# A change to a kernel

A Trainium2 kernel in raw Bass. Each change is traced through the code before it is run; then its result is given, and at the end why.

## The inputs

From the reference program:

~~~python
kernel_name = 'mk_gnn_preln_d4_gnn_r8_2ea745'
~~~

The reference program's inputs, by name, type and shape:

~~~text
x: float32 [12500, 64]
src: int32 [212500]
dst: int32 [212500]
edge_attr_64: float32 [212500, 64]
edge_attr_8: float32 [212500, 8]
edge_type_8: int32 [212500]
L0_gnn_W1: float32 [128, 128]
L0_gnn_b1: float32 [128]
L0_gnn_W2: float32 [128, 128]
L0_gnn_b2: float32 [128]
L0_gnn_W3: float32 [128, 64]
L0_gnn_b3: float32 [64]
L1_gnn_edge_matrix: float32 [8, 4096]
L1_gnn_w_ih: float32 [192, 64]
L1_gnn_w_hh: float32 [192, 64]
L1_gnn_b_ih: float32 [192]
L1_gnn_b_hh: float32 [192]
L2_gnn_pp_W1: float32 [64, 64]
L2_gnn_pp_b1: float32 [64]
L2_gnn_pp_W2: float32 [64, 64]
L2_gnn_pp_b2: float32 [64]
L2_gnn_pi_W1: float32 [128, 64]
L2_gnn_pi_b1: float32 [64]
L2_gnn_pi_W2: float32 [64, 64]
L2_gnn_pi_b2: float32 [64]
L2_gnn_pi_W3: float32 [64, 512]
L2_gnn_ii_W1: float32 [64, 64]
L2_gnn_ii_b1: float32 [64]
L2_gnn_ii_W2: float32 [64, 64]
L2_gnn_ii_b2: float32 [64]
L3_gnn_W1_l: float32 [64, 128]
L3_gnn_b1: float32 [128]
L3_gnn_W1_r: float32 [64, 128]
L3_gnn_W2_l: float32 [128, 64]
L3_gnn_b2: float32 [64]
L3_gnn_W2_r: float32 [128, 64]
~~~

## The kernel

This version passes the check below. Parts that the changes do not touch are left out, as marked.

~~~python
import concourse.bass as bass
from concourse import mybir
from contextlib import ExitStack
F32 = mybir.dt.float32
I32 = mybir.dt.int32
BF16 = mybir.dt.bfloat16
ALU = mybir.AluOpType
ACT = mybir.ActivationFunctionType
AX = mybir.AxisListType
P128 = 128
D = 64
H = 128
NT = 8
NBAS = 8
CE = 512
TL = CE // P128
W = 64
RING = 4
GN = 512
GB = GN // P128
EPS = 1e-5
CLIP = 40.0
def build_gnn(nc, t, out, n_nodes, chunks, np_nodes):
    NP, CH = np_nodes, chunks
    ITERS = CH // RING
    NB = NP // P128
    NG = NP // GN
    PASSES = -(-n_nodes // W)
    assert CH % RING == 0 and ITERS >= 3 and NG % 2 == 0 and NP >= n_nodes + W
    ctx = ExitStack()
    with ctx:
        def sb(name, shape, dt=F32):
            return ctx.enter_context(nc.sbuf_tensor(name, shape, dt))
        def sem(name):
            return ctx.enter_context(nc.semaphore(name))
        def dram(name, shape, dt=F32):
            return nc.dram_tensor(name, shape, dt, kind="Internal").ap()
# ... lines 38 to 61 left out
        ident = sb("ident", [P128, P128])
# ... lines 63 to 68 left out
        IS_BAD, IS_FIT, STEP, AT, TMP = (slice(n, n + 1) for n in range(5))
        mov = sb("mov", [P128, RING, CE])
        win = sb("win", [P128, RING, H])
        outs = sb("outs", [P128, GB, GN])
        gat, sel = (outs[:, 2 * n:2 * n + 2, :].rearrange("p a (b k c) -> p (a b) k c", b=2, k=TL) for n in range(2))
        idx = sb("idx", [P128, RING, TL], I32)
        bas = sb("bas", [3 * NBAS, RING, CE], BF16)
        moved = sb("moved", [H, 2, W])
        pair = sb("pair", [3 * NBAS, 4, P128], BF16)
        ring_mem = scr if NB * D >= 11 * CE else sb("ring_mem", [P128, 11 * CE])
        def ring2(n):
            return ring_mem[:, 2 * n * CE:2 * (n + 1) * CE].rearrange("p (s e) -> p s e", s=2)
        soft1, hid1, soft2, hid2 = (ring2(n) for n in range(4))
        zed = ring_mem[:, 0:8 * CE].rearrange("p (s j e) -> p s j e", s=2, j=4)
        inter = ring2(4)
        tan = ring_mem[:, 10 * CE:11 * CE].rearrange("p (s k c) -> p s k c", s=2, k=TL)
# ... lines 85 to 102 left out
        w_bas = sb("w_bas", [P128, 4, D])
# ... lines 104 to 118 left out
        KPB = NBAS * CH * CE // P128
        PW = max(w for w in range(32, KPB + 1, 32) if KPB % w == 0 and 2 * w <= NB * D and 3 * (w // 2) <= NB * D)
        NPIECE = KPB // PW
        h_flat = h[:, :, :].rearrange("p b c -> p (b c)")
        piece = [h_flat[:, n * PW:(n + 1) * PW] for n in range(2)]
        piece_parts = [scr[:, n * PW // 2:(n + 1) * PW // 2].bitcast(BF16) for n in range(3)]
        ps = ctx.enter_context(nc.psum_tensor("ps", [P128, 8 * 512], F32))
        def bank(n):
            return ps[:, n * 512:(n + 1) * 512]
        loaded = sem("loaded")
        consts = sem("consts")
        flagged = sem("flagged")
        counted = sem("counted")
        folding = sem("folding")
        folded = sem("folded")
        bias_split = sem("bias_split")
# ... lines 135 to 162 left out
        agg_done = sem("agg_done")
        agg_added = sem("agg_added")
# ... lines 165 to 171 left out
        hid2_ready = sem("hid2_ready")
        hid_summed = sem("hid_summed")
        hid_moved = sem("hid_moved")
        inter_done = sem("inter_done")
        inter_moved = sem("inter_moved")
        bas_spread = sem("bas_spread")
        z_done = sem("z_done")
        pre_done = sem("pre_done")
        tanh_done = sem("tanh_done")
        def done(g, it, u, back=0):
            return g + it * RING + (u + 1 + RING - back)
        def done_of(n, g, it, u, step, back=0):
            return g * n + it * (RING * n) + (u * n + step + 1 + RING * n - back)
        LOOPS = ["T0", "A0", "T1", "A1", "T2", "A2", "A3", "A4"]
        ADDS = {
# ... lines 187 to 194 left out
        START = dict(settled=8)
        STORES = dict(T0=(2, 1), T1=(4, 1), T2=(2, 2), A3=(2, 1), A4=(2, 1))
        def at(name, loop, grp, n=0, back=0):
            before = START.get(name, 0) + sum(ADDS[name][k] * NG for k in LOOPS[:LOOPS.index(loop)])
            return grp * ADDS[name][loop] + (before - back * ADDS[name][loop] + n + 1)
        def end(name, loop):
            return at(name, loop, NG - 1, ADDS[name][loop] - 1)
        def stores_by(loop, buf):
            total = 1
            for k in LOOPS[:LOOPS.index(loop)] if loop else LOOPS:
                if k in STORES and buf < STORES[k][0]:
                    total += (NG // 2 if STORES[k][0] == 2 else NG) * STORES[k][1]
            return 16 * total
        def wait_stores(eng, loop):
            for n in range(GB):
                eng.wait_ge(stored[n], stores_by(loop, n))
        AFTER = ["A0", "A1", "A2", "A3", "A4"]
        GATHER = {1: 0, 2: 1, 3: 2, 4: 3}
        WINDOW = {0: 0, 2: 1}
        def passes_of(eng):
            eng.wait_ge(counted, 1)
            return eng.value_load(passes_i[0:1, 0:1], min_val=1, max_val=PASSES)
        def bases_of(kind, c):
            return nc.values_load_multi_w_load_instructions(
                base_i[0:1, bass.ds(c, RING)], engines=[kind], min_val=0, max_val=NP - W,
                skip_runtime_bounds_check_because="the starts are clamped when they are computed")[1]
        def chunk_loop(eng, stages, kind=None, base_lag=0):
            last = max(lag for lag, _ in stages)
            peel = max(1, -(-last // RING))
            def starts(it):
                return bases_of(kind, (it - base_lag // RING) * RING) if kind else None
            def step(it, u, which, bases):
                for lag, stage in which:
                    stage(it + (u - lag) // RING, (u - lag) % RING, bases)
            for it in range(peel):
                bases = starts(it) if it * RING >= base_lag else None
                for u in range(RING):
                    step(it, u, [x_ for x_ in stages if it * RING + u >= x_[0]], bases)
            with eng.Fori(peel, ITERS) as it:
                bases = starts(it)
                for u in range(RING):
                    step(it, u, stages, bases)
            for n in range(last):
                if n % RING == 0:
                    bases = starts(ITERS + n // RING)
                step(ITERS + n // RING, n % RING, [x_ for x_ in stages if n < x_[0]], bases)
        INT = I32
        LOADS = [
# ... lines 243 to 260 left out
        ALL_LOADED = 16 * len(LOADS)
        N_CONSTS = 19
        block = ctx.enter_context(nc.Block())
        @block.sync
        def _(sp):
            for dst, src in LOADS:
                sp.dma_start(dst, src).then_inc(loaded, 16)
            for u in range(RING):
                sp.dma_start(win[0:D, u, :], t["L0_W1"][D:2 * D, :]).then_inc(stored[u], 16)
            for n in range(NPIECE + 1):
                if n < NPIECE:
# ... lines 272 to 284 left out
            P = passes_of(sp)
            def store_groups(loop, tables, width):
                with sp.Fori(0, NG // 2) as i:
                    for s in range(2):
                        sp.wait_ge(settled, at("settled", loop, i * 2 + s))
                        rows = outs[:, s, 0:GB * width * len(tables)].rearrange("p (k c) -> p k c", k=GB)
                        for n, table in enumerate(tables):
                            sp.dma_start(
                                table[bass.ds((i * 2 + s) * GN, GN), :].rearrange("(k p) c -> p k c", p=P128),
                                rows[:, :, n * width:(n + 1) * width]).then_inc(stored[s], 16)
            def windows(e, rows, table, width, extra, used):
                wait_stores(sp, AFTER[e])
                with sp.Fori(0, P) as p:
                    gp = sp.snap(p * CH)
                    sp.wait_ge(windowed, P * e + p + 1)
                    sp.sem_inc(sp_turn, 1)
                    with sp.Fori(0, ITERS) as it:
                        base = bases_of(mybir.EngineType.SP, it * RING)
                        for u in range(RING):
                            used(gp, it, u)
                            sp.sem_inc(sp_turn, 1)
                            for dst, src in extra:
                                sp.dma_start(dst[:, u, :], src[:, bass.ds((it * RING + u) * CE, CE)]) \
                                  .then_inc(win_loaded[u], 16)
                            sp.dma_start(mov[rows, u, :].bitcast(I32),
                                         t["dst_row"][:, bass.ds((it * RING + u) * CE, CE)].to_broadcast([D, CE])) \
                              .then_inc(win_loaded[u], 16)
                            sp.dma_start(win[rows, u, 0:width], table[bass.ds(base[u], W), :]) \
                              .then_inc(win_loaded[u], 16)
            def used0(g, it, u):
                sp.wait_ge(mm1_done, done(g, it, u, RING))
            def used2(g, it, u):
                sp.wait_ge(inter_done, done(g, it, u, RING))
                sp.sem_inc(sp_turn, 1)
                sp.wait_ge(bas_spread, done_of(4, g, it, u, 3, 4 * RING))
            store_groups("T0", [tab_g], H)
            windows(0, slice(D, P128), tab_g, H, [(mov[0:D], t["ea64_T"])], used0)
            with sp.Fori(0, NG) as j:
                for k in range(GB):
                    sp.wait_ge(settled, at("settled", "T1", j, k))
                    sp.dma_start(
# ... lines 326 to 336 left out
        def _(pool):
            made = [0]
            def const(ins):
                made[0] += 1
                ins.then_inc(consts, 1)
                pool.wait_ge(consts, made[0])
# ... lines 343 to 364 left out
            P = passes_of(pool)
            pool.wait_ge(normed, 5)
            nc.gpsimd.tensor_tensor(x[:, :, :], x[:, :, :], h[:, :, :], ALU.add).then_inc(residual, 1)
            def clear_acc(loop):
                pool.wait_ge(staged, end("staged", loop))
                nc.gpsimd.memset(acc[0:D, :], 0.0).then_inc(cleared, 1)
            def gather(e, table, free):
                with pool.Fori(0, P) as p:
# ... lines 373 to 375 left out
                    def stage(it, u, _):
                        pool.wait_ge(idx_ready, done(g, it, u))
                        if free is agg_done:
                            pool.wait_ge(agg_done, done(ga, it, u, RING))
                        else:
                            pool.wait_ge(inter_done, done(gi, it, u, RING))
                        pool.sem_inc(pool_turn, 1)
                        for k in range(TL):
                            nc.gpsimd.indirect_dma_start(
                                out=gat[:, u, k, :], out_offset=None, in_=table,
                                in_offset=bass.IndirectOffsetOnAxis(ap=idx[:, u, k:k + 1], axis=0),
                            ).then_inc(gathered[u], 16)
# ... lines 388 to 398 left out
            wait_stores(pool, "A4")
            gather(4, tab_q, agg_done)
        @block.vector
        def _(dve):
            for s_, n in ((settled, START["settled"]), (idx_ready, RING), (selT_built, RING), (sel_built, RING),
                          (agg_added, RING), (clipped1, RING), (hid1_ready, RING), (clipped2, RING),
                          (hid2_ready, RING), (z_done, 4 * RING)):
                dve.sem_inc(s_, n)
            steps = [0]
            def order(ins):
                steps[0] += 1
                ins.then_inc(dve_order, 1)
                dve.wait_ge(dve_order, steps[0])
# ... lines 412 to 434 left out
            P = passes_of(dve)
# ... lines 436 to 459 left out
            def norm(n):
                order(nc.vector.tensor_reduce(out=mean[:, :], in_=x[:, :, :], axis=AX.X, op=ALU.add))
                order(nc.vector.tensor_scalar(mean[:, :], mean[:, :], 1.0 / D, None, ALU.mult))
                nc.vector.tensor_tensor(h[:, :, :], x[:, :, :], mean[:, :].unsqueeze(2).to_broadcast(wide),
                                        ALU.subtract).then_inc(normed, 1)
                dve.wait_ge(normed, 5 * n + 2)
                nc.vector.tensor_reduce(out=rstd[:, :], in_=scr_nb, axis=AX.X, op=ALU.add).then_inc(normed, 1)
                dve.wait_ge(normed, 5 * n + 4)
                order(nc.vector.reciprocal(rstd[:, :], rstd[:, :]))
                nc.vector.scalar_tensor_tensor(out=h[:, :, :], in0=h[:, :, :], scalar=0.0,
                                               in1=rstd[:, :].unsqueeze(2).to_broadcast(wide),
                                               op0=ALU.max, op1=ALU.mult).then_inc(normed, 1)
            def set_windows(e, p):
                w0 = dve.snap((P * e + p) * 4)
                if e > 0:
                    dve.wait_ge(window_order, w0)
                nc.vector.tensor_scalar(base_f[:, :], first_f[:, :], flag[:, IS_FIT], flag[:, AT], ALU.mult, ALU.add) \
                    .then_inc(window_order, 1)
                dve.wait_ge(window_order, w0 + 1)
                nc.vector.tensor_scalar(base_f[:, :], base_f[:, :], 0.0, float(NP - W), ALU.max, ALU.min) \
                    .then_inc(window_order, 1)
                dve.wait_ge(window_order, w0 + 2)
                nc.vector.tensor_copy(base_i[0:1, :], base_f[0:1, :])
                nc.vector.tensor_scalar(node_of[:, :], base_f[:, :], lane_w[:, 0:1], None, ALU.add)
                nc.vector.tensor_tensor(by_chunk[0], by_chunk[1],
                                        base_f[:, :].unsqueeze(2).to_broadcast([P128, CH, TL]), ALU.subtract) \
                    .then_inc(window_order, 1)
                nc.vector.tensor_tensor(flag[:, AT], flag[:, AT], flag[:, STEP], ALU.add).then_inc(window_order, 1)
                dve.wait_ge(window_order, w0 + 4)
                dve.sem_inc(windowed, 1)
            def edge_phase(e, make):
                order(nc.vector.memset(flag[:, AT], 0.0))
                dve.wait_ge(cleared, e + 1)
                wait_stores(dve, AFTER[e])
                with dve.Fori(0, P) as p:
                    set_windows(e, p)
                    chunk_loop(dve, make(p), mybir.EngineType.DVE, ADD_LAG[e])
            ADD_LAG = {0: 8, 1: 4, 2: 8, 3: 4, 4: 4}
            def add_stage(e, p, rows, banks):
                ga = dve.snap((P * e + p) * CH)
                def stage(it, u, base):
                    dve.wait_ge(agg_done, done(ga, it, u))
                    dve.wait_ge(agg_added, done(ga, it, u, 1))
                    into = acc[0:rows, bass.ds(base[u], W)]
                    nc.vector.tensor_tensor(into, into, bank(banks[u % len(banks)])[0:rows, 0:W], ALU.add) \
                        .then_inc(agg_added, 1)
                return stage
            def sel_stage(e, p):
                ga = dve.snap((P * e + p) * CH)
                def stage(it, u, _):
                    dve.wait_ge(agg_done, done(ga, it, u, RING))
                    at_ = rel[:, bass.ds((it * RING + u) * TL, TL)]
                    nc.vector.tensor_tensor(sel[:, u, :, :], at_.unsqueeze(2).to_broadcast([P128, TL, W]),
                                            iota_w[:, :].unsqueeze(1).to_broadcast([P128, TL, W]), ALU.is_equal) \
                        .then_inc(sel_built, 1)
                return stage
            def selT_stage(e, p, rows, n_loads):
                gw = dve.snap((P * WINDOW[e] + p) * ITERS)
                def stage(it, u, _):
                    dve.wait_ge(win_loaded[u], (gw + it) * (16 * n_loads) + 16 * n_loads)
                    nc.vector.tensor_scalar(mov[rows, u, :], mov[rows, u, :].bitcast(I32),
                                            node_of[rows, bass.ds(it * RING + u, 1)], None, ALU.is_equal) \
                        .then_inc(selT_built, 1)
                return stage
            def idx_stage(e, p, numbers):
                g = dve.snap(p * CH if e == 2 else (P * e + p) * CH)
                def stage(it, u, _):
                    dve.wait_ge(inter_done if e == 2 else agg_done, done(g, it, u, RING))
                    nc.vector.tensor_scalar(idx[:, u, :], numbers[:, bass.ds((it * RING + u) * TL, TL)], 0.0, None,
                                            ALU.add).then_inc(idx_ready, 1)
                return stage
            def edge_mlp(p):
                g = dve.snap(p * CH)
                def soft(ready, softened, used, clip_src, soft_buf, hid_buf, bank0):
                    def stage(it, u, _):
                        dve.wait_ge(softened, done_of(2, g, it, u, 1))
                        dve.wait_ge(used, done(g, it, u, 2))
                        nc.vector.tensor_tensor(hid_buf[:, u % 2, :], bank(bank0 + u % 2), soft_buf[:, u % 2, :],
                                                ALU.max).then_inc(ready, 1)
                    return stage
                def clip(made, ready, clipped, soft_buf, bank0):
                    def stage(it, u, _):
                        dve.wait_ge(made, done(g, it, u))
                        dve.wait_ge(ready, done(g, it, u, 2))
                        nc.vector.tensor_scalar(soft_buf[:, u % 2, :], bank(bank0 + u % 2), CLIP, None, ALU.min) \
                            .then_inc(clipped, 1)
                    return stage
                return [(3, soft(hid1_ready, softened1, mm2_done, None, soft1, hid1, 0)),
                        (5, soft(hid2_ready, softened2, hid_summed, None, soft2, hid2, 2)),
                        (2, clip(mm1_done, hid1_ready, clipped1, soft1, 0)),
                        (4, clip(mm2_done, hid2_ready, clipped2, soft2, 2)),
                        (0, selT_stage(0, p, slice(D, P128), 3)),
                        (4, sel_stage(0, p)),
                        (8, add_stage(0, p, D + 1, (6, 7)))]
            def interaction(p):
                g = dve.snap(p * CH)
                def z_stage(it, u, _):
                    dve.wait_ge(inter_moved, done(g, it, u))
                    dve.wait_ge(pre_done, done(g, it, u, 2))
                    for j in range(4):
                        dve.wait_ge(bas_spread, done_of(4, g, it, u, j))
                        nc.vector.tensor_tensor(zed[:, u % 2, j, :], bank(2 + j % 2), inter[:, u % 2, :],
                                                ALU.mult).then_inc(z_done, 1)
                return [(0, idx_stage(2, p, src_i)),
                        (2, selT_stage(2, p, slice(0, D), 3)),
                        (4, z_stage),
                        (5, sel_stage(2, p)),
                        (8, add_stage(2, p, D, (6, 7)))]
            def plain(e, numbers):
                return lambda p: [(0, idx_stage(e, p, numbers)), (2, sel_stage(e, p)),
                                  (4, add_stage(e, p, D, (4, 5, 6, 7)))]
            def node_loop(loop, body, n_steps=1):
                with dve.Fori(0, NG // 2) as i:
                    for n in range(n_steps):
                        for s in range(2):
                            body(n, i * 2 + s, s, i)
            def free_outs(loop, i, buf):
                dve.wait_ge(stored[buf], i * (16 * STORES[loop][1]) + stores_by(loop, buf))
            def blocks(j):
                return bass.ds(j * GB, GB)
            norm(0)
            def t0(n, j, s, i):
                dve.wait_ge(formed, at("formed", "T0", j))
                free_outs("T0", i, s)
                nc.vector.tensor_copy(outs[:, s, :], bank(2 + s)).then_inc(settled, 1)
# ... lines 585 to 587 left out
            def a0(n, j, s, i):
                dve.wait_ge(turned, at("turned", "A0", j))
                v = bank(s).rearrange("p (k c) -> p k c", k=GB)
                nc.vector.tensor_scalar(cnt[:, blocks(j)], v[:, :, D], 1.0, None, ALU.max).then_inc(mixed, 1)
                nc.vector.tensor_tensor(x[:, blocks(j), :], x[:, blocks(j), :], v[:, :, 0:D], ALU.add) \
                    .then_inc(settled, 1)
# ... lines 594 to 604 left out
            def a1(n, j, s, i):
# ... lines 606 to 610 left out
                if n == 1:
                    dve.wait_ge(mixed, at("mixed", "A1", j - s, s))
                    nc.vector.tensor_tensor(cand[:, s], cand[:, s], v[:, :, 2 * D:3 * D], ALU.add).then_inc(mixed, 1)
                if n == 2:
                    dve.wait_ge(shaped, at("shaped", "A1", j - s, 2 + s))
# ... lines 616 to 620 left out
                if n == 4:
                    dve.wait_ge(mixed, at("mixed", "A1", j - s, 6 + s))
                    nc.vector.tensor_tensor(delta[:, s], delta[:, s], cand[:, s], ALU.add).then_inc(mixed, 1)
                if n == 5:
                    dve.wait_ge(mixed, at("mixed", "A1", j - s, 8 + s))
# ... lines 626 to 630 left out
            def t2(n, j, s, i):
                dve.wait_ge(formed, at("formed", "T2", j - s, 2 + s))
                free_outs("T2", i, s)
                nc.vector.tensor_copy(outs[:, s, :], bank(2 + s)).then_inc(settled, 1)
            node_loop("T2", t2)
            edge_phase(2, interaction)
            def a2(n, j, s, i):
                dve.wait_ge(formed, at("formed", "A2", j))
                v = bank(2 + s)[:, 0:GB * D].rearrange("p (k c) -> p k c", k=GB)
                nc.vector.tensor_tensor(x[:, blocks(j), :], x[:, blocks(j), :], v, ALU.add).then_inc(settled, 1)
# ... lines 641 to 661 left out
            def a4(n, j, s, i):
                dve.wait_ge(turned, at("turned", "A4", j))
                free_outs("A4", i, s)
                for k in range(GB):
                    ins = nc.vector.scalar_tensor_tensor(
                        out=outs[:, s, k * D:(k + 1) * D], in0=bank(s)[:, k * D:(k + 1) * D],
                        scalar=cnt[:, bass.ds(j * GB + k, 1)], in1=x[:, j * GB + k, :],
                        op0=ALU.mult, op1=ALU.add)
                ins.then_inc(settled, 1)
            node_loop("A4", a4)
        @block.scalar
        def _(act):
# ... lines 674 to 676 left out
            P = passes_of(act)
            def norm(n):
                act.preload_act_table_set("sqrt_and_others")
                act.wait_ge(normed, 5 * n + 1)
                nc.scalar.activation(scr[:, :], h_flat, ACT.Square).then_inc(normed, 1)
                act.wait_ge(normed, 5 * n + 3)
                nc.scalar.activation(rstd[:, :], rstd[:, :], ACT.Sqrt, scale=1.0 / D, bias=eps_c[:, 0:1]) \
                    .then_inc(normed, 1)
                act.wait_ge(normed, 5 * n + 5)
            def node_loop(steps):
                with act.Fori(0, NG // 2) as i:
                    for step in steps:
                        for s in range(2):
                            step(i * 2 + s, s)
            def stage(loop, rows, with_h):
                def step(j, s):
                    n = ADDS["settled"][loop] - 1
                    act.wait_ge(settled, at("settled", loop, j, n, back=2))
                    act.sem_inc(act_turn, 1)
                    if rows:
                        ins = nc.scalar.activation(stage_a[0:rows, s, :], acc[0:rows, bass.ds(j * GN, GN)], ACT.Copy)
                    if with_h:
                        ins = nc.scalar.activation(stage_h[:, s], h[:, bass.ds(j * GB, GB), :], ACT.Copy)
                    ins.then_inc(staged, 1)
                return step
            def lift_h(loop):
                def step(j, s):
                    n = ADDS["turned"][loop]
                    act.wait_ge(turned, at("turned", loop, j - s, s))
                    nc.scalar.activation(hT[0:D, s, :], bank(s)[0:D, :], ACT.Copy).then_inc(lifted, 1)
                return step
            def sums_ready(e):
                act.wait_ge(agg_added, P * ((e + 1) * CH) + RING)
            norm(0)
            node_loop([stage("T0", 0, True), lift_h("T0")])
            act.preload_act_table_set("natural_log_exp_and_others")
            with act.Fori(0, P) as p:
                g = act.snap(p * CH)
                def soften(clipped, softened, buf):
                    def stage_(it, u, _):
                        act.wait_ge(clipped, done(g, it, u))
                        nc.scalar.activation(buf[:, u % 2, :], buf[:, u % 2, :], ACT.Exp).then_inc(softened, 1)
                        act.wait_ge(softened, done_of(2, g, it, u, 0))
                        nc.scalar.activation(buf[:, u % 2, :], buf[:, u % 2, :], ACT.Ln, bias=1.0).then_inc(softened, 1)
                    return stage_
                def move(it, u, _):
                    act.wait_ge(hid_summed, done(g, it, u))
                    act.wait_ge(agg_done, done(g, it, u, 2))
                    nc.scalar.activation(moved[:, u % 2, :], bank(4 + u % 2)[:, 0:W], ACT.Copy).then_inc(hid_moved, 1)
                chunk_loop(act, [(2, soften(clipped1, softened1, soft1)), (4, soften(clipped2, softened2, soft2)),
                                 (5, move)])
# ... lines 728 to 733 left out
            def sigmoid(j, s):
                act.wait_ge(formed, at("formed", "A1", j))
                v = ps[:, (2 + 2 * s) * 512:(4 + 2 * s) * 512].rearrange("p (k c) -> p k c", k=GB)
                nc.scalar.activation(gates[:, s], v[:, :, 0:2 * D], ACT.Sigmoid).then_inc(shaped, 1)
            def tanh(j, s):
                act.wait_ge(mixed, at("mixed", "A1", j - s, 2 + s))
                nc.scalar.activation(cand[:, s], cand[:, s], ACT.Tanh).then_inc(shaped, 1)
            node_loop([stage("A1", D, True), lift_h("A1"), sigmoid, tanh])
            norm(2)
            act.preload_act_table_set("exp_and_others")
            def tanh_pp(j, s):
                act.wait_ge(formed, at("formed", "T2", j - s, s))
                nc.scalar.activation(tT[0:D, s, :], bank(4 + s)[0:D, :], ACT.Tanh).then_inc(shaped, 1)
            node_loop([stage("T2", 0, True), lift_h("T2"), tanh_pp])
            with act.Fori(0, P) as p:
                g = act.snap(p * CH)
                ga = act.snap((P * 2 + p) * CH)
                def move_inter(it, u, _):
                    act.wait_ge(inter_done, done(g, it, u))
                    act.wait_ge(z_done, done_of(4, g, it, u, 3, 2 * 4))
                    nc.scalar.activation(inter[0:D, u % 2, :], bank(u % 2)[0:D, :], ACT.Copy)
                    nc.scalar.activation(inter[D:P128, u % 2, :], bank(u % 2)[0:D, :], ACT.Copy) \
                        .then_inc(inter_moved, 1)
                def tanh_ii(it, u, _):
                    act.wait_ge(pre_done, done(g, it, u))
                    act.wait_ge(agg_done, done(ga, it, u, 2))
                    nc.scalar.activation(tan[:, u % 2], bank(4 + u % 2)[:, 0:TL * D].rearrange("p (k c) -> p k c", k=TL),
                                         ACT.Tanh).then_inc(tanh_done, 1)
                chunk_loop(act, [(3, move_inter), (6, tanh_ii)])
            sums_ready(2)
            node_loop([stage("A2", D + 1, False)])
            norm(3)
            sums_ready(3)
            def own_part(j, s):
                act.wait_ge(formed, at("formed", "A3", j - s, s))
                nc.scalar.activation(self_part[:, s, :], bank(4 + s), ACT.Copy).then_inc(shaped, 1)
            def relu(j, s):
                act.wait_ge(mixed, at("mixed", "A3", j))
                nc.scalar.activation(hidn[:, s, :], hidn[:, s, :], ACT.Relu).then_inc(shaped, 1)
            def lift_hid(j, s):
                act.wait_ge(turned, at("turned", "A3", j - s, 2 + s))
                nc.scalar.activation(tT[:, s, :], bank(s), ACT.Copy).then_inc(lifted, 1)
            node_loop([stage("A3", D, True), lift_h("A3"), own_part, relu, lift_hid])
            sums_ready(4)
            node_loop([stage("A4", D, False)])
        @block.tensor
        def _(pe):
            for s_, n in ((agg_done, RING), (mm1_done, RING), (mm2_done, RING), (hid_summed, RING),
                          (inter_done, RING), (bas_spread, 4 * RING), (pre_done, RING)):
                pe.sem_inc(s_, n)
            mm = nc.tensor.matmul
            pe.wait_ge(loaded, ALL_LOADED)
            pe.wait_ge(consts, N_CONSTS)
            mm(bank(0)[0:D, 0:D], r_w1aT, r_w2, start=True, stop=True)
            mm(bank(0)[0:D, D:2 * D], r_w1bT, r_w2, start=True, stop=True).then_inc(folding, 1)
# ... lines 789 to 798 left out
            P = passes_of(pe)
            def node_loop(steps):
                with pe.Fori(0, NG // 2) as i:
                    for step in steps:
                        for s in range(2):
                            step(i * 2 + s, s)
            def turn_h(loop):
                def step(j, s):
                    pe.wait_ge(staged, at("staged", loop, j))
                    pe.sem_inc(pe_turn, 1)
                    for k in range(GB):
                        last = nc.tensor.transpose(bank(s)[0:D, k * P128:(k + 1) * P128], stage_h[:, s, k, :], ident[:, :])
                    last.then_inc(turned, 1)
                return step
            def turn_acc(loop, rows, step_cols):
                def step(j, s):
                    pe.wait_ge(staged, at("staged", loop, j))
                    pe.sem_inc(pe_turn, 1)
                    for k in range(GB):
                        last = nc.tensor.transpose(bank(s)[:, k * step_cols:k * step_cols + rows],
                                                   stage_a[0:rows, s, k * P128:(k + 1) * P128], ident[0:rows, 0:rows])
                    last.then_inc(turned, 1)
                return step
            def sum_stage(e, p, width, values, n_values, banks, summed=agg_done):
                ga = pe.snap((P * e + p) * CH)
                def stage(it, u, _):
                    n_values(it, u)
                    pe.wait_ge(sel_built, done(ga, it, u))
                    if summed is agg_done:
                        pe.wait_ge(agg_added, done(ga, it, u, len(banks)))
                    for k in range(TL):
                        last = mm(bank(banks[u % len(banks)])[0:width, 0:W], values(u)[:, k, :], sel[:, u, k, :],
                                  start=k == 0, stop=k == TL - 1)
                    last.then_inc(summed, 1)
                return stage
            def rows_g(j, s):
                pe.wait_ge(lifted, at("lifted", "T0", j))
                for k in range(GB):
                    last = mm(bank(2 + s)[:, k * H:(k + 1) * H], hT[:, s, k * P128:(k + 1) * P128], w_l0n[:, :],
                              start=True, stop=True)
                last.then_inc(formed, 1)
            node_loop([turn_h("T0"), rows_g])
            with pe.Fori(0, P) as p:
                g = pe.snap(p * CH)
                def hid2_here(it, u):
                    pe.wait_ge(hid2_ready, done(g, it, u))
                def mm2(it, u, _):
                    pe.wait_ge(hid1_ready, done(g, it, u))
                    pe.wait_ge(hid2_ready, done(g, it, u, 2))
                    out_ = bank(2 + u % 2).rearrange("p (k c) -> p k c", k=TL)
                    mm(out_, ones_b[:, :], bpart[:, 0:H].unsqueeze(1).to_broadcast([3, TL, H]), start=True, stop=False)
                    for k in range(TL):
                        last = mm(out_[:, k, :], hid1[:, u % 2, k * P128:(k + 1) * P128], w_l0m[:, :],
                                  start=False, stop=k == TL - 1)
                    last.then_inc(mm2_done, 1)
                def mm1(it, u, _):
                    pe.wait_ge(selT_built, done(g, it, u))
                    pe.wait_ge(hid1_ready, done(g, it, u, 2))
                    mm(bank(u % 2), win[:, u, :], mov[:, u, :], start=True, stop=True).then_inc(mm1_done, 1)
                def to_acc(it, u, _):
                    pe.wait_ge(hid_moved, done(g, it, u))
                    pe.wait_ge(agg_added, done(g, it, u, 2))
                    out_ = bank(6 + u % 2)[0:D + 1, 0:W]
                    for k in range(TL):
                        mm(out_, b_l0o[:, :], sel[:, u, k, :], start=k == 0, stop=False)
                    mm(out_, w_l0o[:, :], moved[:, u % 2, :], start=False, stop=True).then_inc(agg_done, 1)
                chunk_loop(pe, [
                    (5, sum_stage(0, p, H, lambda u: hid2[:, u % 2, :].rearrange("p (k c) -> p k c", k=TL),
                                  hid2_here, (4, 5), hid_summed)),
                    (3, mm2), (1, mm1), (6, to_acc)])
            node_loop([turn_acc("A0", D + 1, P128)])
            def gathered_here(e, p):
                gg = pe.snap((P * GATHER[e] + p) * ITERS)
                return lambda it, u: pe.wait_ge(gathered[u], (gg + it) * (16 * TL) + 16 * TL)
            def plain(e):
                with pe.Fori(0, P) as p:
                    chunk_loop(pe, [(0, sum_stage(e, p, D, lambda u: gat[:, u], gathered_here(e, p), (4, 5, 6, 7)))])
            def rows_msg(j, s):
                pe.wait_ge(lifted, at("lifted", "T1", j))
                for k in range(GB):
                    pe.wait_ge(settled, at("settled", "T1", j, k, back=1))
                    mm(bank(2 + k), hT[0:D, s, k * P128:(k + 1) * P128], w_typ[:, :], start=True, stop=True) \
                        .then_inc(formed, 1)
            node_loop([turn_h("T1"), rows_msg])
            plain(1)
            def gru(j, s):
                pe.wait_ge(lifted, at("lifted", "A1", j))
                for k in range(GB):
                    out_ = ps[:, (2 + 2 * s) * 512 + k * 4 * D:(2 + 2 * s) * 512 + (k + 1) * 4 * D]
                    mm(out_, stage_a[0:D, s, k * P128:(k + 1) * P128], w_ih[:, :], start=True, stop=False)
                    last = mm(out_, hT[:, s, k * P128:(k + 1) * P128], w_hh[:, :], start=False, stop=True)
                last.then_inc(formed, 1)
            node_loop([turn_h("A1"), gru])
            def pp1(j, s):
                pe.wait_ge(lifted, at("lifted", "T2", j))
                mm(bank(4 + s)[0:D, :], w_pp1[:, :], hT[:, s, :], start=True, stop=True).then_inc(formed, 1)
            def rows_uv(j, s):
                pe.wait_ge(shaped, at("shaped", "T2", j))
                for k in range(GB):
                    last = mm(bank(2 + s)[:, k * H:(k + 1) * H], tT[0:D + 1, s, k * P128:(k + 1) * P128], w_uv[:, :],
                              start=True, stop=True)
                last.then_inc(formed, 1)
            node_loop([turn_h("T2"), pp1, rows_uv])
            with pe.Fori(0, P) as p:
                g = pe.snap(p * CH)
                here = gathered_here(2, p)
                def inter_stage(it, u, _):
                    pe.wait_ge(selT_built, done(g + P * CH, it, u))
                    here(it, u)
                    pe.wait_ge(inter_moved, done(g, it, u, 2))
                    for k in range(TL):
                        cols = slice(k * P128, (k + 1) * P128)
                        mm(bank(u % 2)[0:D, cols], gat[:, u, k, :], ident[:, :], start=True, stop=False)
                        last = mm(bank(u % 2)[0:D, cols], win[0:D, u, 0:D], mov[0:D, u, cols], start=False, stop=True)
                    last.then_inc(inter_done, 1)
                def spread(it, u, j):
                    pe.wait_ge(z_done, done_of(4, g, it, u, j, 2))
                    mm(bank(2 + j % 2), pair[:, j, :], bas[:, u, :], start=True, stop=True).then_inc(bas_spread, 1)
                def weigh(it, u, j):
                    out_ = bank(4 + u % 2)[:, 0:TL * D].rearrange("p (k c) -> p k c", k=TL)
                    if j == 0:
                        pe.wait_ge(tanh_done, done(g, it, u, 2))
                        mm(out_, ones_b[:, :], bpart[:, H:H + D].unsqueeze(1).to_broadcast([3, TL, D]),
                           start=True, stop=False)
                    pe.wait_ge(z_done, done_of(4, g, it, u, j))
                    for k in range(TL):
                        last = mm(out_[:, k, :], zed[:, u % 2, j, k * P128:(k + 1) * P128], w_bas[:, j, :],
                                  start=False, stop=j == 3 and k == TL - 1)
                    if j == 3:
                        last.then_inc(pre_done, 1)
                def tan_here(it, u):
                    pe.wait_ge(tanh_done, done(g, it, u))
                chunk_loop(pe, [
                    (3, inter_stage),
                    (4, lambda it, u, _: (spread(it, u, 0), spread(it, u, 1))),
                    (5, lambda it, u, _: weigh(it, u, 0)), (4, lambda it, u, _: spread(it, u, 2)),
                    (5, lambda it, u, _: weigh(it, u, 1)), (4, lambda it, u, _: spread(it, u, 3)),
                    (5, lambda it, u, _: (weigh(it, u, 2), weigh(it, u, 3))),
                    (7, sum_stage(2, p, D, lambda u: tan[:, u % 2], tan_here, (6, 7)))])
            def result2(j, s):
                pe.wait_ge(staged, at("staged", "A2", j))
                for k in range(GB):
                    last = mm(bank(2 + s)[:, k * D:(k + 1) * D], stage_a[0:D + 1, s, k * P128:(k + 1) * P128],
                              w_ii2[:, :], start=True, stop=True)
                last.then_inc(formed, 1)
            node_loop([result2])
            plain(3)
            def turn3(j, s):
                pe.wait_ge(staged, at("staged", "A3", j))
                pe.sem_inc(pe_turn, 1)
                for k in range(GB):
                    last = nc.tensor.transpose(bank(s)[0:D, k * P128:(k + 1) * P128], stage_h[:, s, k, :], ident[:, :])
                last.then_inc(turned, 1)
            def conv1(j, s):
                pe.wait_ge(lifted, at("lifted", "A3", j - s, s))
                for k in range(GB):
                    cols = slice(k * P128, (k + 1) * P128)
                    mm(bank(2 + s)[:, cols], stage_a[0:D, s, cols], w_c1l[:, :], start=True, stop=True)
                    last = mm(bank(4 + s)[:, cols], hT[:, s, cols], w_c1r[:, :], start=True, stop=True)
                last.then_inc(formed, 1)
            def turn_hid(j, s):
                pe.wait_ge(shaped, at("shaped", "A3", j - s, 2 + s))
                pe.sem_inc(pe_turn, 1)
                for k in range(GB):
                    cols = slice(k * P128, (k + 1) * P128)
                    last = nc.tensor.transpose(bank(s)[:, cols], hidn[:, s, cols], ident[:, :])
                last.then_inc(turned, 1)
            def conv2(j, s):
                pe.wait_ge(lifted, at("lifted", "A3", j - s, 2 + s))
                for k in range(GB):
                    cols = slice(k * P128, (k + 1) * P128)
                    mm(bank(2 + s)[:, cols], tT[:, s, cols], w_c2[:, :], start=True, stop=False)
                    last = mm(bank(2 + s)[:, cols], ones[0:1, :], b_c2[:, :], start=False, stop=True)
                last.then_inc(formed, 1)
# ... lines 973 to 975 left out
def lay_out(i, RNG=RING):
# ... lines 977 to 984 left out
    def pad(v, fill):
        return np.concatenate([v, np.full((ep - e,) + v.shape[1:], fill, v.dtype)])
    def edge_major(v):
        return np.ascontiguousarray(v.reshape(chunks * TL, P128).T)
    def row(v):
        return np.ascontiguousarray(v.reshape(1, -1))
    def col(v):
        return np.ascontiguousarray(v.reshape(-1, 1))
    src, dst, typ = pad(a["src"], 0), pad(a["dst"], -1), pad(a["edge_type_8"], 0)
    first = np.concatenate([a["dst"][::CE], np.zeros(chunks - len(a["dst"][::CE]), a["dst"].dtype)])
    g = dict(
# ... lines 996 to 1002 left out
        A_T=np.ascontiguousarray(a["L1_gnn_edge_matrix"].reshape(NT, D, D).transpose(2, 0, 1)).reshape(D, NT * D),
# ... lines 1004 to 1014 left out
def kernel(**inputs):
# ... lines 1016 to 1020 left out
    for name, a in laid.items():
        arrays[f"in_{name}"] = a
        args[name] = nc.dram_tensor(f"in_{name}", a.shape, mybir.dt.from_np(a.dtype), kind="ExternalInput").ap()
    out = nc.dram_tensor("out_nodes", [npn, D], F32, kind="ExternalOutput").ap()
# ... lines 1025 to 1028 left out
~~~

## The check

Each version is built for the chip and then run in the instruction-level simulator with its race detector on. The run must end, and the outputs must be finite and agree with the reference within bounds. A version can fail by a data race, a semaphore race, a deadlock, NaN or inf, wrong values, a read of memory that it has not written, or a refusal by the build. The simulator fills memory that was never written with NaN and refuses most reads of bytes that still belong to an earlier tile. The race detector takes semaphore waits and drains, with what follows from them, as order. Queue order serves between TensorE's matmuls and transposes, except in the row-tile case below; on another engine it does not order a compute instruction's write after an earlier compute instruction's read, whatever the distance. It also counts as data races, when nothing orders them, two engines on one PSUM bank and 32-partition quadrant, reads included; two matmuls from different row tiles of one tiling mode into one bank and quadrant; and two Pool instructions in which different Q7 cores both read or both write the same 16 partitions, the cores being counted from each operand's start partition. A wait on an engine's compute instruction covers its earlier compute instructions. Most reads of SBUF or PSUM bytes last written under another tensor's name are refused, padding included.

## Change 1, to the kernel above

~~~diff
--- before.py
+++ after.py
@@ -125,6 +125,11 @@
         ps = ctx.enter_context(nc.psum_tensor("ps", [P128, 8 * 512], F32))
         def bank(n):
             return ps[:, n * 512:(n + 1) * 512]
+        def spots_of(*banks):
+            return [bank(n)[:, 0:W] for n in banks]
+        def pre_of(u):
+            return bank(6)[:, (u % 2) * TL * D:(u % 2 + 1) * TL * D].rearrange("p (k c) -> p k c", k=TL)
+        SPOTS2 = [bank(7)[:, n * W:(n + 1) * W] for n in range(RING)]
         loaded = sem("loaded")
         consts = sem("consts")
         flagged = sem("flagged")
@@ -316,7 +321,7 @@
             def used2(g, it, u):
                 sp.wait_ge(inter_done, done(g, it, u, RING))
                 sp.sem_inc(sp_turn, 1)
-                sp.wait_ge(bas_spread, done_of(4, g, it, u, 3, 4 * RING))
+                sp.wait_ge(bas_spread, done_of(2, g, it, u, 1, 2 * RING))
             store_groups("T0", [tab_g], H)
             windows(0, slice(D, P128), tab_g, H, [(mov[0:D], t["ea64_T"])], used0)
             with sp.Fori(0, NG) as j:
@@ -402,7 +407,7 @@
         def _(dve):
             for s_, n in ((settled, START["settled"]), (idx_ready, RING), (selT_built, RING), (sel_built, RING),
                           (agg_added, RING), (clipped1, RING), (hid1_ready, RING), (clipped2, RING),
-                          (hid2_ready, RING), (z_done, 4 * RING)):
+                          (hid2_ready, RING), (z_done, 2 * RING)):
                 dve.sem_inc(s_, n)
             steps = [0]
             def order(ins):
@@ -495,13 +500,13 @@
                     set_windows(e, p)
                     chunk_loop(dve, make(p), mybir.EngineType.DVE, ADD_LAG[e])
             ADD_LAG = {0: 8, 1: 4, 2: 8, 3: 4, 4: 4}
-            def add_stage(e, p, rows, banks):
+            def add_stage(e, p, rows, spots):
                 ga = dve.snap((P * e + p) * CH)
                 def stage(it, u, base):
                     dve.wait_ge(agg_done, done(ga, it, u))
                     dve.wait_ge(agg_added, done(ga, it, u, 1))
                     into = acc[0:rows, bass.ds(base[u], W)]
-                    nc.vector.tensor_tensor(into, into, bank(banks[u % len(banks)])[0:rows, 0:W], ALU.add) \
+                    nc.vector.tensor_tensor(into, into, spots[u % len(spots)][0:rows, :], ALU.add) \
                         .then_inc(agg_added, 1)
                 return stage
             def sel_stage(e, p):
@@ -550,24 +555,26 @@
                         (4, clip(mm2_done, hid2_ready, clipped2, soft2, 2)),
                         (0, selT_stage(0, p, slice(D, P128), 3)),
                         (4, sel_stage(0, p)),
-                        (8, add_stage(0, p, D + 1, (6, 7)))]
+                        (8, add_stage(0, p, D + 1, spots_of(6, 7)))]
             def interaction(p):
                 g = dve.snap(p * CH)
                 def z_stage(it, u, _):
                     dve.wait_ge(inter_moved, done(g, it, u))
                     dve.wait_ge(pre_done, done(g, it, u, 2))
-                    for j in range(4):
-                        dve.wait_ge(bas_spread, done_of(4, g, it, u, j))
-                        nc.vector.tensor_tensor(zed[:, u % 2, j, :], bank(2 + j % 2), inter[:, u % 2, :],
+                    for n in range(2):
+                        dve.wait_ge(bas_spread, done_of(2, g, it, u, n))
+                        spread = ps[:, (2 + 2 * n) * 512:(4 + 2 * n) * 512].rearrange("p (j e) -> p j e", j=2)
+                        nc.vector.tensor_tensor(zed[:, u % 2, 2 * n:2 * n + 2, :], spread,
+                                                inter[:, u % 2, :].unsqueeze(1).to_broadcast([P128, 2, CE]),
                                                 ALU.mult).then_inc(z_done, 1)
                 return [(0, idx_stage(2, p, src_i)),
                         (2, selT_stage(2, p, slice(0, D), 3)),
                         (4, z_stage),
                         (5, sel_stage(2, p)),
-                        (8, add_stage(2, p, D, (6, 7)))]
+                        (8, add_stage(2, p, D, SPOTS2))]
             def plain(e, numbers):
                 return lambda p: [(0, idx_stage(e, p, numbers)), (2, sel_stage(e, p)),
-                                  (4, add_stage(e, p, D, (4, 5, 6, 7)))]
+                                  (4, add_stage(e, p, D, spots_of(4, 5, 6, 7)))]
             def node_loop(loop, body, n_steps=1):
                 with dve.Fori(0, NG // 2) as i:
                     for n in range(n_steps):
@@ -750,15 +757,14 @@
                 ga = act.snap((P * 2 + p) * CH)
                 def move_inter(it, u, _):
                     act.wait_ge(inter_done, done(g, it, u))
-                    act.wait_ge(z_done, done_of(4, g, it, u, 3, 2 * 4))
+                    act.wait_ge(z_done, done_of(2, g, it, u, 1, 2 * 2))
                     nc.scalar.activation(inter[0:D, u % 2, :], bank(u % 2)[0:D, :], ACT.Copy)
                     nc.scalar.activation(inter[D:P128, u % 2, :], bank(u % 2)[0:D, :], ACT.Copy) \
                         .then_inc(inter_moved, 1)
                 def tanh_ii(it, u, _):
                     act.wait_ge(pre_done, done(g, it, u))
                     act.wait_ge(agg_done, done(ga, it, u, 2))
-                    nc.scalar.activation(tan[:, u % 2], bank(4 + u % 2)[:, 0:TL * D].rearrange("p (k c) -> p k c", k=TL),
-                                         ACT.Tanh).then_inc(tanh_done, 1)
+                    nc.scalar.activation(tan[:, u % 2], pre_of(u), ACT.Tanh).then_inc(tanh_done, 1)
                 chunk_loop(act, [(3, move_inter), (6, tanh_ii)])
             sums_ready(2)
             node_loop([stage("A2", D + 1, False)])
@@ -779,7 +785,7 @@
         @block.tensor
         def _(pe):
             for s_, n in ((agg_done, RING), (mm1_done, RING), (mm2_done, RING), (hid_summed, RING),
-                          (inter_done, RING), (bas_spread, 4 * RING), (pre_done, RING)):
+                          (inter_done, RING), (bas_spread, 2 * RING), (pre_done, RING)):
                 pe.sem_inc(s_, n)
             mm = nc.tensor.matmul
             pe.wait_ge(loaded, ALL_LOADED)
@@ -819,15 +825,15 @@
                                                    stage_a[0:rows, s, k * P128:(k + 1) * P128], ident[0:rows, 0:rows])
                     last.then_inc(turned, 1)
                 return step
-            def sum_stage(e, p, width, values, n_values, banks, summed=agg_done):
+            def sum_stage(e, p, width, values, n_values, spots, summed=agg_done):
                 ga = pe.snap((P * e + p) * CH)
                 def stage(it, u, _):
                     n_values(it, u)
                     pe.wait_ge(sel_built, done(ga, it, u))
                     if summed is agg_done:
-                        pe.wait_ge(agg_added, done(ga, it, u, len(banks)))
+                        pe.wait_ge(agg_added, done(ga, it, u, len(spots)))
                     for k in range(TL):
-                        last = mm(bank(banks[u % len(banks)])[0:width, 0:W], values(u)[:, k, :], sel[:, u, k, :],
+                        last = mm(spots[u % len(spots)][0:width, :], values(u)[:, k, :], sel[:, u, k, :],
                                   start=k == 0, stop=k == TL - 1)
                     last.then_inc(summed, 1)
                 return stage
@@ -864,7 +870,7 @@
                     mm(out_, w_l0o[:, :], moved[:, u % 2, :], start=False, stop=True).then_inc(agg_done, 1)
                 chunk_loop(pe, [
                     (5, sum_stage(0, p, H, lambda u: hid2[:, u % 2, :].rearrange("p (k c) -> p k c", k=TL),
-                                  hid2_here, (4, 5), hid_summed)),
+                                  hid2_here, spots_of(4, 5), hid_summed)),
                     (3, mm2), (1, mm1), (6, to_acc)])
             node_loop([turn_acc("A0", D + 1, P128)])
             def gathered_here(e, p):
@@ -872,7 +878,7 @@
                 return lambda it, u: pe.wait_ge(gathered[u], (gg + it) * (16 * TL) + 16 * TL)
             def plain(e):
                 with pe.Fori(0, P) as p:
-                    chunk_loop(pe, [(0, sum_stage(e, p, D, lambda u: gat[:, u], gathered_here(e, p), (4, 5, 6, 7)))])
+                    chunk_loop(pe, [(0, sum_stage(e, p, D, lambda u: gat[:, u], gathered_here(e, p), spots_of(4, 5, 6, 7)))])
             def rows_msg(j, s):
                 pe.wait_ge(lifted, at("lifted", "T1", j))
                 for k in range(GB):
@@ -911,30 +917,31 @@
                         mm(bank(u % 2)[0:D, cols], gat[:, u, k, :], ident[:, :], start=True, stop=False)
                         last = mm(bank(u % 2)[0:D, cols], win[0:D, u, 0:D], mov[0:D, u, cols], start=False, stop=True)
                     last.then_inc(inter_done, 1)
-                def spread(it, u, j):
-                    pe.wait_ge(z_done, done_of(4, g, it, u, j, 2))
-                    mm(bank(2 + j % 2), pair[:, j, :], bas[:, u, :], start=True, stop=True).then_inc(bas_spread, 1)
-                def weigh(it, u, j):
-                    out_ = bank(4 + u % 2)[:, 0:TL * D].rearrange("p (k c) -> p k c", k=TL)
-                    if j == 0:
+                def spread(it, u, n):
+                    pe.wait_ge(z_done, done_of(2, g, it, u, n, 2))
+                    for j in (2 * n, 2 * n + 1):
+                        last = mm(bank(2 + j), pair[:, j, :], bas[:, u, :], start=True, stop=True)
+                    last.then_inc(bas_spread, 1)
+                def weigh(it, u, n):
+                    out_ = pre_of(u)
+                    if n == 0:
                         pe.wait_ge(tanh_done, done(g, it, u, 2))
                         mm(out_, ones_b[:, :], bpart[:, H:H + D].unsqueeze(1).to_broadcast([3, TL, D]),
                            start=True, stop=False)
-                    pe.wait_ge(z_done, done_of(4, g, it, u, j))
-                    for k in range(TL):
-                        last = mm(out_[:, k, :], zed[:, u % 2, j, k * P128:(k + 1) * P128], w_bas[:, j, :],
-                                  start=False, stop=j == 3 and k == TL - 1)
-                    if j == 3:
+                    pe.wait_ge(z_done, done_of(2, g, it, u, n))
+                    for j in (2 * n, 2 * n + 1):
+                        for k in range(TL):
+                            last = mm(out_[:, k, :], zed[:, u % 2, j, k * P128:(k + 1) * P128], w_bas[:, j, :],
+                                      start=False, stop=j == 3 and k == TL - 1)
+                    if n == 1:
                         last.then_inc(pre_done, 1)
                 def tan_here(it, u):
                     pe.wait_ge(tanh_done, done(g, it, u))
                 chunk_loop(pe, [
                     (3, inter_stage),
-                    (4, lambda it, u, _: (spread(it, u, 0), spread(it, u, 1))),
-                    (5, lambda it, u, _: weigh(it, u, 0)), (4, lambda it, u, _: spread(it, u, 2)),
-                    (5, lambda it, u, _: weigh(it, u, 1)), (4, lambda it, u, _: spread(it, u, 3)),
-                    (5, lambda it, u, _: (weigh(it, u, 2), weigh(it, u, 3))),
-                    (7, sum_stage(2, p, D, lambda u: tan[:, u % 2], tan_here, (6, 7)))])
+                    (4, lambda it, u, _: spread(it, u, 0)), (5, lambda it, u, _: weigh(it, u, 0)),
+                    (4, lambda it, u, _: spread(it, u, 1)), (5, lambda it, u, _: weigh(it, u, 1)),
+                    (7, sum_stage(2, p, D, lambda u: tan[:, u % 2], tan_here, SPOTS2))])
             def result2(j, s):
                 pe.wait_ge(staged, at("staged", "A2", j))
                 for k in range(GB):
~~~

### Trace

**Step 1. The hunks.**
- `spots_of`, `pre_of` and `SPOTS2` are new names. `SPOTS2` is four 64-column pieces of bank 7, and `pre_of(u)` is one of two 256-column halves of bank 6.
- SP `used2`: the `bas_spread` count goes from 4 to 2 per chunk.
- DVE init: `z_done` starts at 2*RING.
- `add_stage` takes `spots`. Phase 0 gets banks 6, 7, the plain phases get 4..7, and phase 2 gets `SPOTS2`.
- `z_stage`: two multiplies per chunk, each reading two banks (2,3, then 4,5).
- ACT: `move_inter` counts `z_done` by 2, and `tanh_ii` reads `pre_of(u)`.
- PE init: `bas_spread` starts at 2*RING. `sum_stage` takes `spots`, with reuse distance `len(spots)`.
- PE `spread` and `weigh` work in pairs, `weigh` accumulates into bank 6, the stage list is reordered, and the phase 2 sum writes `SPOTS2`.

**Step 2. Shapes and legality.** `bank(7)[:, n * W:(n + 1) * W]` for n = 0..3 covers columns 0..255. `pre_of` gives TL*D = 4*64 = 256 columns for u%2 = 0 and 256..511 for 1, so it stays inside one 512-column bank. The DVE view `ps[:, 1024:2048]` becomes [128, 2, 512], matched by the `zed` pair and the broadcast `inter`. There is one PSUM tensor input, `inter` is in SBUF, and the output is SBUF fp32. The skill allows one PSUM tensor input per VectorE instruction, and it says that on TRN2 several PSUM banks can be read by one instruction. Each matmul still targets one bank. No refusal appears here.

**Step 3. Counts.** `done_of(2, g, it, u, n)` = 2g + 8it + 2u + n + 1 + 8. With the initial 8, chunk 0 gives 9 and 10, and chunk 1 gives 11 and 12. `z_done` rises twice per chunk, and so does `bas_spread`.
- `spread` with back=2 asks for the same half of the preceding chunk: 7 and 8 for chunk 0, met by the initial 8.
- `move_inter` with back=4 asks for 6 on chunk 0, and for chunk c it asks for the second half of c-2. This matches the two-slot `inter`.
- `used2` with back=8 asks for the second spread of the chunk four earlier, which has read the `bas` slot.

All increments of each semaphore come from one engine, so no wait can be met by a different mixture. The counts agree.

**Step 4. Is there a cycle?** At PE step s the order is inter(s-3), spread(s-4) half 0, weigh(s-5) half 0, spread(s-4) half 1, weigh(s-5) half 1, sum(s-7). At step 5, spread(1,0) needs z(0,0), which needs spread(0,0) of step 4. spread(1,1) needs z(0,1), whose spread(0,1) was also at step 4. z(c) needs `pre_done` of c-2, produced at PE step c+3, before spread(c) at c+4. Nothing waits on a later item of its own queue, so no deadlock is seen.

**Step 5. Banks 2 to 5 in phase 2.** DVE reads 2,3 after `bas_spread` half 0, while PE may go on to write 4,5. PE rewrites 2,3 for the next chunk only after `z_done` of half 0. Banks 4,5 no longer hold `pre`, which has moved to 6. Before the loop, ACT's reads of banks 4,5 in `tanh_pp` are waited for through `shaped` in `rows_uv`. These banks are clean.

**Step 6. Bank 6 accumulation bits.** The bias matmul of chunk c has `start=True` and clears the whole bank's bits. Does an open group live in the other half? weigh(c-1) halves 0 and 1 both lie at step c+4, and weigh(c) begins at step c+5. The earlier group is complete and its data stay, so no sum is lost. In bank 7 each sum's four matmuls are consecutive on PE, so the same holds.

**Step 7. Bank 6 between PE and ACT.** The writer waits `pe.wait_ge(tanh_done, done(g, it, u, 2))`. The reader waits `act.wait_ge(pre_done, done(g, it, u))`, then reads `pre_of(u)`. Take chunks 4 and 5. `tanh_ii(4)` reads columns 0..255 of bank 6 once `pre_done` reaches chunk 4. weigh(5) writes columns 256..511 of the same bank once `tanh_done` covers chunk 3. Formerly the two were banks 4 and 5; now it is one bank over all 128 partitions.

Does another wait order weigh(5) after `tanh_ii(4)`?
- weigh(5) is at PE step 10. It waits `z_done` of chunk 5, whose z waited `inter_moved` of 5. On ACT, move_inter(5) lies at step 8, whereas tanh(4) lies at step 10; step 8 covers only tanh up to 1, step 7's.
- inter(7) at PE step 10 waits `inter_moved` of 5, which is the same ACT step 8.
- spread(6) waits `z_done` of 5, which gives no more.
- sum(2) at PE step 9 waits `tanh_done` of 2. sum(3) comes at the end of step 10, after weigh(5).

The strongest is `tanh_done` of 3. tanh(4) is therefore unordered with weigh(5), and `tanh_ii(4)` does not wait for weigh(5) in the other direction. The skill states that the rule is by bank and quadrant, whatever the columns, and that such overlap raises `PSUM_COLLISION`. This is a fault.

**Step 8. Bank 7 between PE and DVE.** PE's sum waits `pe.wait_ge(agg_added, done(ga, it, u, len(spots)))`, now with 4. For chunk 8 this asks for the add of chunk 4. The add of 7 reads `spots[3]` after `agg_done` of 7, while sum(8) writes `spots[0]`, both in bank 7, partitions 0..63.

Other orders for sum(8) at PE step 15:
- `sel_built` of 8 lies at DVE step 13, before add(5), so it covers add(4).
- weigh(10) waits z(10), at DVE step 14 before add(6), so it covers add(5).
- inter(12) waits selT(12), also at DVE step 14 before add(6).

Adds 6 and 7 remain unordered with sum(8). The previous two-bank form waited with distance 2 and used alternate banks, so its in-flight add was in the other bank. This is a second fault of the same kind.

**Step 9. Remaining places.** Phase 0 and the plain phases pass separate whole banks through `spots_of`, with `[0:rows, :]` of width W equal to the old slice. The distances `len` = 2 and 4 are unchanged. Crossing into A2, result2 writes banks 2,3 after `staged`, past the phase's sums, which follow all of its z work. The left-out part of `gather` does not touch these banks in the printed lines.

**Step 10. Weighing.** Shapes, counts, accumulation and slot order hold. Two packings put concurrent engines into one bank: bank 6 (PE against ACT, from chunks 0 and 1 on) and bank 7 (PE against DVE, from the first sums on). Neither has an ordering wait, and bank 6 is reached first. No deadlock or never-written read comes before. The forecast is a data race, as a PSUM bank conflict.

Verdict before the run: it fails with a data race (chance of passing: 4 in 100).

### Result

The version failed with a data race.

~~~text
PsumBankConflict: PSUM bank conflict (core 0): Activation READ(ps) and the earlier PE WRITE(ps) both use PSUM bank 6, partitions 0-31, and nothing orders them: the earlier instruction is PE instruction #9049 and engine Activation is only synchronized with PE instructions through #9038.
Prior Instruction I-5754 :  PE Matmult out=[dt.float32@ps_set+3520:[[4096, 128], [1, 64]]] in=[dt.float32@w_bas_set+64:[[256, 128], [1, 64]], dt.float32@scr_set+2944:[[6656, 128], [1, 128]]] start_tensor_calc=False stop_tensor_calc=False tile_size=(128, 128) tile_position=(0, 0) 
Current Instruction I-4526 : ACT Activation wait:S[agg_done]>=R[Activation_tmp_4523] out=[dt.float32@scr_set+5120:[[6656, 128], [1, 256]]] in=[dt.float32@ps_set+3072:[[4096, 128], [1, 256]], 0, 1, 0] func=ActivationFunctionType.Tanh  update:S[tanh_done]++1
~~~

## Trying a fix

Step 7 found it: ACT's `tanh_ii` reads ps+3072, bank 6's even half; PE's `weigh` writes ps+3520, column 448, with j=1, k=3 of an odd chunk. The writer must wait for the preceding chunk's tanh. Step 8's bank 7 twin needs the preceding add, only for `SPOTS2`.

~~~diff
--- before.py
+++ after.py
@@ -832,5 +832,5 @@
                     pe.wait_ge(sel_built, done(ga, it, u))
                     if summed is agg_done:
-                        pe.wait_ge(agg_added, done(ga, it, u, len(spots)))
+                        pe.wait_ge(agg_added, done(ga, it, u, 1 if spots is SPOTS2 else len(spots)))
                     for k in range(TL):
                         last = mm(spots[u % len(spots)][0:width, :], values(u)[:, k, :], sel[:, u, k, :],
@@ -926,5 +926,5 @@
                     out_ = pre_of(u)
                     if n == 0:
-                        pe.wait_ge(tanh_done, done(g, it, u, 2))
+                        pe.wait_ge(tanh_done, done(g, it, u, 1))
                         mm(out_, ones_b[:, :], bpart[:, H:H + D].unsqueeze(1).to_broadcast([3, TL, D]),
                            start=True, stop=False)
~~~

Each writer of banks 6 and 7 now follows the preceding chunk's reader. The risk is a cycle. At PE step s, `weigh` needs tanh(s-6), whose needs lie at PE step s-1 or in inter(s-3), issued earlier. The sum needs add(s-8), behind z(s-4), whose two spreads precede the sum in step s. No cycle follows, and separate-bank phases keep their distances. A hidden hazard elsewhere is the remaining doubt. Chance of passing: 90 in 100.

The patched version passed the check.

The passing run confirms both waits together; neither was tested alone, and the patched version was not run on a chip. It cures the fault without excess order: phase 2 gives up `weigh` beside the preceding tanh, and a sum beside the preceding add. "The writer must wait" is too strong, since a bank per parity, as before the change, also keeps the two engines apart. "Each writer of banks 6 and 7" holds in phase 2 only: `to_acc` keeps distance 2 on alternate banks.

## Why change 1 failed

The Trainium skill's page "PSUM — Partial Sum Buffer" gives the rule that decides the case: the hazard goes by bank and quadrant, even for disjoint columns. It reports collisions measured on trn2 with error 1004 and mostly wrong reads, so such an overlap can give wrong values on a chip too. Before the change the same two-chunk wait was enough, because `bank(4 + u % 2)` gave each parity its own bank.

The trace in hindsight. The forecast of the trace was right, and steps 7 and 8 decide the case. The failing run showed bank 6 only. Step 8's second fault, sums against adds in bank 7 at distance 4, follows from the code: sum 8 is ordered after the adds up to 5, not after 6 and 7. No run showed it by itself. The patched version closes it with distance 1 for `SPOTS2`, and its pass also bears out that neither shorter wait makes a cycle. With that distance the four spots of bank 7 bring no overlap of a sum with an earlier add.

To carry over. When a change packs alternating PSUM buffers of two engines into one bank, recheck every reuse wait: a distance of two that was enough with a bank per parity leaves the neighbouring chunk's access in the same bank and quadrant unordered, whatever the columns, unless some other wait orders it.
